# A change to a kernel

A Trainium2 kernel in raw Bass. Each change is traced through the code before it is run; then its result is given, and at the end why.

## The inputs

From the reference program:

~~~python
kernel_name = 'mk_seq_postln_d2_jaxref_r4_d9ccb4'
~~~

The reference program's inputs, by name, type and shape:

~~~text
L0_attn_x: float32 [4, 512, 512]
L0_attn_W_qkv: float32 [512, 3072]
L0_attn_W_out: float32 [2048, 512]
L0_attn_s: float32 [1, 8, 4]
L0_ffn_lut: float32 [16]
L0_ffn_gate_idx: int32 [1376, 512]
L0_ffn_up_idx: int32 [1376, 512]
L0_ffn_down_idx: int32 [512, 1376]
L1_attn_W_Q: float32 [32, 512, 64]
L1_attn_W_K: float32 [8, 512, 64]
L1_attn_W_V: float32 [8, 512, 64]
L1_attn_W_O: float32 [8, 64, 512]
L1_ffn_w_gate_up: float32 [4096, 512]
L1_ffn_w_proj: float32 [512, 2048]
~~~

## The kernel

This version passes the check below. Parts that the changes do not touch are left out, as marked.

~~~python
import itertools
from contextlib import ExitStack
import concourse.bass as bass
from concourse import mybir
ALU = mybir.AluOpType
ACT = mybir.ActivationFunctionType
AX = mybir.AxisListType
F32 = mybir.dt.float32
F32R = mybir.dt.float32r
BF16 = mybir.dt.bfloat16
U16 = mybir.dt.uint16
I32 = mybir.dt.int32
P = 128
B, L, D = 4, 512, 512
KT = D // P
# ... lines 16 to 25 left out
INTER = 1376
IT = (INTER + P - 1) // P
LUT = 16
TW = 2 * KT * P + D
LUT_COLS = 2 * KT * INTER + IT * D
# ... lines 31 to 66 left out
FIRST_TILES = 3
LUT_CHUNKS_FIRST = -(-TW * FIRST_TILES // LC)
def lut_tiles(pairs, tile0):
    return [tuple(m[:] for m in tile0)] + [tuple(m[:, 0:TW] for m in pairs[it]) for it in range(1, FIRST_TILES)]
# ... lines 71 to 73 left out
UNITS = B * NKV
# ... lines 75 to 83 left out
def first_attention(s, pairs, tile0):
    nc = s.nc
    with ExitStack() as ctx:
# ... lines 87 to 184 left out
        tile_in = [sem(f"b_tile_in{i}") for i in range(FIRST_TILES)]
# ... lines 186 to 195 left out
        tiles = lut_tiles(pairs, tile0)
        norm, first_rows = s.norm, rows_of(s, 0)
        @block.sync
        def _(sp):
# ... lines 200 to 245 left out
            def load_tiles():
# ... lines 247 to 249 left out
                for it in range(FIRST_TILES):
                    sp.dma_start(tiles[it][1].bitcast(F32), lut_weights(s, it)).then_inc(tile_in[it], 16)
# ... lines 252 to 281 left out
        def _(pe):
            def turn_x(b, tiles=range(KT)):
                if tiles[0] == 0:
                    pe.wait_ge(x_in[b], 16)
                for kt in tiles:
# ... lines 287 to 314 left out
                                               spread[:, t, :, :].rearrange("p h d -> p (h d)"), s.ident[:])
                last.then_inc(rb_m, 1)
            def project_out(t, bank):
                tok = slice(P * t, P * (t + 1))
                mm3(nc, bank, [(o[0][:, p, tok], o[1][:, p, tok]) for p in range(NPAIR)],
                    [(wo[0][:, p, :], wo[1][:, p, :]) for p in range(NPAIR)]).then_inc(out_m, 1)
            def early_turn(g, b, st, before, this):
                u = B * g + b
                if st == 0 and this:
                    if before:
                        pe.wait_ge(o_norm, 2 * u - 1)
                    if b == 0 and before:
                        pe.wait_ge(raw_lo, 3 * g + 1)
                    project("q1", b, 0, 6)
                more = this and u + 1 < UNITS
                if st == 1 and more:
                    pe.wait_ge(rope_in, NBLOCK * u + 3)
                    if b == B - 1:
                        pe.wait_ge(raw_lo, 3 * g + 3)
                    project("kv", b + 1, 0, 4)
                if st == 2 and more:
                    project("kv", b + 1, 8, 12)
                if st == 3 and before:
                    if this:
                        pe.wait_ge(rope_in, NBLOCK * u + (4 if more else 3))
                    else:
# ... lines 341 to 348 stand in the diff
                    else:
                        pe.wait_ge(rope_in, NBLOCK * u + 4)
                    stand(s, pe)
                    transpose_v()
                if st == 5 and more:
                    project("q0", b + 1, 6, 12)
                if st in (6, 7) and before:
                    if this:
# ... lines 357 to 364 stand in the diff
                if st == 0 and this:
                    project("q1", b, 6, 12)
                if st == 1 and more:
                    project("kv", b + 1, 4, 8)
                if st == 4 and more:
                    pe.wait_ge(v_done, u + 2)
                    project("q0", b + 1, 0, 6)
                if st == 5 and before:
                    if more:
                        pe.wait_ge(rope_in, NBLOCK * u + 5)
                    elif this:
                        pe.wait_ge(o_norm, 2 * u)
                    if b == 1:
# ... lines 378 to 387 stand in the diff
                    else:
                        pe.wait_ge(rope_in, 5)
                    pe.wait_ge(spread_done, 2 * u + 1)
                    transpose_spread()
            def scores(g, b, st, before):
                u = B * g + b
                n = STEPS * u + st
                h, c = divmod(st, 2)
                if st == 0:
                    pe.wait_ge(stacked, 64 * (NBLOCK * u + 2))
                if st == 4:
                    pe.wait_ge(stacked, 64 * (NBLOCK * u + 3))
                if before or st >= 2:
                    pe.wait_ge(s_free, n - 1)
                banks = [2 * (st % 2) + i for i in range(2)]
                tiles = [2 * c + i for i in range(2)]
                for bank, t in zip(banks, tiles):
                    nc.tensor.matmul(s.S[:, bank, :], qs[:, h, P * t:P * (t + 1)], kh[:, b % 2, :],
                                     start=True, stop=False)
                for bank, t in zip(banks, tiles):
                    lo = max(0, t - 1) * P
                    nc.tensor.matmul(s.S[:, bank, lo:(t + 1) * P], ident_bf[:],
                                     window[:, 2 * P - ((t + 1) * P - lo):2 * P], start=False, stop=False)
                for bank, t in zip(banks, tiles):
                    last = nc.tensor.matmul(s.S[:, bank, :], qs[:, h, P * t:P * (t + 1)], kl[:, b % 2, :],
# ... lines 413 to 476 left out
        def _(pool):
# ... lines 478 to 484 left out
            def rope_rest(r, rows):
                pool.wait_ge(rope_hi, r + 1)
                nc.gpsimd.tensor_tensor(rope_l[rows, :], rope_x[rows, :], rope_h[rows, :].bitcast(F32),
                                        ALU.subtract).then_inc(rope_lo, 1)
# ... lines 489 to 502 left out
            def o_rest(pair, p):
                pool.wait_ge(o_hi, pair + 1)
                nc.gpsimd.tensor_tensor(o[1][:, p, :], o32[:], o[0][:, p, :].bitcast(F32),
                                        ALU.subtract).then_inc(o_lo, 1)
# ... lines 507 to 520 left out
            def weight_rest(count, part, whi, wlo):
                pool.wait_ge(raw_hi, count)
                nc.gpsimd.tensor_tensor(wlo, part, whi.bitcast(F32), ALU.subtract).then_inc(raw_lo, 1)
            def unit(g, b, before, this):
                u = B * g + b
                more = this and u + 1 < UNITS
                full, half = slice(0, P), slice(0, HD)
                for st in range(STEPS):
# ... lines 529 to 538 left out
                        spread_out(2 * u - 1)
                    if st == 1 and not this:
                        tile_rest(2)
                    if st == 1 and this:
                        for i in (1, 2):
                            candidate(u, i)
                            put_candidate(b, i)
                    if st == 2 and more and b == B - 1:
                        weight_rest(3 * g + 4, raw_w[:, :, W_REST], wq[0][:, :, W_REST], wq[1][:, :, W_REST])
                    if st == 3 and more:
                        rotate(NBLOCK * u + 3, half)
                    if st == 3 and this:
                        candidate(u, 3)
                        put_candidate(b, 3)
                    if st == 3 and more:
                        rope_rest(NBLOCK * u + 3, half)
                    if st == 4:
                        if before:
                            o_rest(2 * u - 1, 1)
                        if this:
                            candidate(u, 4)
                            put_candidate(b, 4)
                    if st == 5 and this:
                        denominators(2 * u, 0)
                        candidate(u, 5)
                        put_candidate(b, 5)
# ... lines 565 to 577 stand in the diff
                        candidate(u, 7)
                        put_candidate(b, 7)
                        if b == 0:
                            weight_rest(3 * g + 2, raw_o, wo[0][:], wo[1][:])
                        if not more:
                            tile_rest(1)
            def tile_rest(it):
                pool.wait_ge(tile_hi, it + 1)
                hi, lo = tiles[it]
                nc.gpsimd.tensor_tensor(lo, lo.bitcast(F32), hi.bitcast(F32), ALU.subtract).then_inc(tile_lo, 1)
            weight_rest(1, raw_w, wq[0][:], wq[1][:])
            pool.wait_ge(const_in, 16 * 5)
            rotate(0, slice(0, HD))
            rope_rest(0, slice(0, HD))
            pool.wait_ge(rope_lo, 1)
            for count in (rope_cos, rope_sin, rope_r, rope_lo):
                pool.sem_inc(count, 1)
            pool.wait_ge(lut_diff, 1)
            for b in range(B):
                unit(0, b, b > 0, True)
            for g in range(1, NKV):
                for b in range(B):
                    unit(g, b, True, True)
            unit(NKV, 0, True, False)
        @block.scalar
        def _(act):
# ... lines 604 to 658 left out
            def weight_split(count, part, whi):
                act.wait_ge(raw_in, 16 * count)
                nc.scalar.copy(whi, part).then_inc(raw_hi, 1)
            def unit(g, b, before, this):
                u = B * g + b
                more = this and u + 1 < UNITS
                full, half = slice(0, P), slice(0, HD)
                for st in range(STEPS):
                    late = this if st >= 5 else before
                    if this if st >= 1 else before:
                        negated_maximum(g, b, st)
                    if st % 2 and late:
                        if before or st > 5:
                            low_half(g, b, st)
                        else:
                            low_half_first(g, b, st)
                    if this if st >= 3 else before:
                        j = STEPS * u + st - 3
                        for i in range(2):
                            act.wait_ge(t_ready, 2 * j + 1 + i)
                            nc.scalar.copy(pT[0][:, i, :], s.T[:, i, :]).then_inc(t_hi, 1)
                    if st == 0 and before:
                        o_split(2 * u - 2, 0)
                    if st == 2 and more:
                        rope_evacuate(NBLOCK * u + 3, None)
                    if st == 4 and before:
                        o_split(2 * u - 1, 1)
                    if st == 5 and more:
                        rope_evacuate(NBLOCK * u + 4, u + 2)
# ... lines 688 to 697 stand in the diff
                        continue
                    if st == 0:
# ... lines 700 to 707 stand in the diff
                        rope_split(NBLOCK * u + 4, full)
                    if st == 7 and b == 0:
                        if before:
                            act.wait_ge(out_m, QT * u)
                        weight_split(2 * g + 2, raw_o, wo[0][:])
                    if st == 5 and b == 2 and g + 1 < NKV:
                        act.wait_ge(rope_m, NBLOCK * u + 5)
                        weight_split(2 * g + 3, raw_w[:, :, W_FIRST], wq[0][:, :, W_FIRST])
                    if st == 1 and b == B - 1 and g + 1 < NKV:
                        act.wait_ge(rope_m, NBLOCK * u + 3)
                        weight_split(2 * g + 3, raw_w[:, :, W_REST], wq[0][:, :, W_REST])
            def tile_split(it):
                act.wait_ge(tile_in[it], 16)
                hi, lo = tiles[it]
                nc.scalar.copy(hi, lo.bitcast(F32)).then_inc(tile_hi, 1)
            def turned_high(b, which=range(KT)):
                for kt in which:
                    n = KT * b + kt
                    act.wait_ge(xt_ready, n + 1)
                    nc.scalar.copy(xT_hi[kt][:, L * b:L * (b + 1)], turn_banks[n % nturn]).then_inc(xt_hi, 1)
            turned_high(0, (0, 1))
            weight_split(1, raw_w, wq[0][:])
            turned_high(0, (2, 3))
            act.wait_ge(const_in, 16 * 5)
            nc.scalar.copy(window[:], rope_x[:, 0:2 * P]).then_inc(window_cast, 1)
            nc.scalar.copy(ident_bf[:], s.ident[:]).then_inc(window_cast, 1)
# ... lines 734 to 752 left out
        def _(dve):
# ... lines 754 to 794 left out
                nc.vector.tensor_tensor(xt, xt, bank, ALU.add).then_inc(x_added, 1)
            def rope_swap(r, rows):
                dve.wait_ge(rope_in, r + 1)
                stand(s, dve)
                nc.vector.stream_shuffle(rope_s[rows, :], rope_x[rows, :], SWAP16).then_inc(rope_sh, 1)
            def v_split(v_index, par):
                dve.wait_ge(v_m, v_index + 1)
                mv = s.M[:, 0:QT * HD].rearrange("p (t d) -> p t d", t=QT)
                nc.vector.tensor_copy(v[:, par, :, 0:HD], mv).then_inc(v_hi, 1)
                dve.wait_ge(v_hi, v_index + 1)
                nc.vector.tensor_tensor(v[:, par, :, HD:P], mv, v[:, par, :, 0:HD].bitcast(F32),
                                        ALU.subtract).then_inc(v_done, 1)
            def unit(g, b, before, this):
                u = B * g + b
                more = this and u + 1 < UNITS
                full, half = slice(0, P), slice(0, HD)
                for st in range(STEPS):
                    if st % 2 and (this if st >= 5 else before):
                        add_halves(g, b, st)
                    if st == 4 and more:
                        v_split(u + 1, (b + 1) % 2)
                    if this if st >= 3 else before:
                        for i in range(2):
                            dve.wait_ge(t_hi, 2 * (STEPS * u + st - 3) + 1 + i)
                            nc.vector.tensor_tensor(pT[1][:, i, :], s.T[:, i, :], pT[0][:, i, :].bitcast(F32),
                                                    ALU.subtract).then_inc(t_lo, 1)
# ... lines 821 to 832 stand in the diff
                        if before:
                            dve.wait_ge(nm_ready, STEPS * u)
                            stand(s, dve)
                        nc.vector.tensor_scalar(nsink_g[:], sink[:, bass.ds(GQ * g, GQ)], -1.0, None,
                                                ALU.mult).then_inc(sink_done, 1)
                    if st == 1 and before:
                        reciprocals(2 * u - 1)
                    if st == 5 and this:
# ... lines 841 to 848 stand in the diff
                        select(u - 1, 6)
                    if st == 0 and this:
                        rope_swap(NBLOCK * u + 2, full)
# ... lines 852 to 859 stand in the diff
                    if st == 1:
                        take_bit(1)
                    if st == 2:
                        if more:
                            rope_swap(NBLOCK * u + 3, half)
                        select(u, 1)
                    if st == 3:
                        take_bit(2)
                    if st == 4:
                        select(u, 2)
                        take_bit(3)
                    if st == 5:
                        if more:
                            rope_swap(NBLOCK * u + 4, full)
                        select(u, 3)
                    if st == 6:
                        select(u, 4)
                    if st == 7:
                        select(u, 5)
                        if more:
                            take_bit0(u + 1, b + 1)
            def x_first(t):
                return s.x[:, t, :]
            def turned_low(b, which=range(KT)):
                for kt in which:
                    n = KT * b + kt
                    cols = slice(L * b, L * (b + 1))
                    dve.wait_ge(xt_hi, n + 1)
                    nc.vector.tensor_tensor(xT_lo[kt][:, cols], turn_banks[n % nturn], xT_hi[kt][:, cols].bitcast(F32),
                                            ALU.subtract).then_inc(xt_lo, 1)
# ... lines 890 to 904 left out
            nc.vector.tensor_tensor(first_l, first_x, first_h.bitcast(F32), ALU.subtract).then_inc(first_lo, 1)
# ... lines 906 to 908 left out
            nc.vector.tensor_tensor(lut_step[:], ends[:, :, 1], ends[:, :, 0], ALU.subtract).then_inc(lut_diff, 1)
# ... lines 910 to 934 left out
def norm_stats(s, n, x_of, b, dve, half=None):
    nc = s.nc
    tiles = range(QT) if half is None else range(QT // 2 * half, QT // 2 * (half + 1))
    for t in tiles:
        nc.vector.bn_stats(n.stats[:, t, :], x_of(t)).then_inc(n.stats_done, 1)
    for t in tiles:
# ... lines 941 to 946 left out
def norm_apply(s, n, x_of, xn, b, dve, half=None):
    nc = s.nc
    if half != 1:
        dve.wait_ge(n.dev_done, b + 1)
        nc.vector.reciprocal(n.rstd[:], n.dev[:]).then_inc(n.rstd_done, 1)
        dve.wait_ge(n.rstd_done, b + 1)
    for t in range(QT) if half is None else range(QT // 2 * half, QT // 2 * (half + 1)):
        nc.vector.tensor_scalar(xn[:, t, :], x_of(t), n.mv[:, t, 0:1], n.rstd[:, t:t + 1],
                                ALU.subtract, ALU.mult).then_inc(n.xn_done, 1)
def norm_vector(s, n, x_of, xn, b, dve):
    norm_stats(s, n, x_of, b, dve)
    norm_apply(s, n, x_of, xn, b, dve)
NORM_IT = 3
def norm_between(s, n, xn, b, dve, step, x_of=None):
    x_of = x_of or (lambda t: s.x[:, QT * (b % B) + t, :])
    if step in (0, 1):
        norm_stats(s, n, x_of, b, dve, step)
    if step in (3, 4):
        norm_apply(s, n, x_of, xn, b, dve, step - 3)
def rows_of(s, b):
    return s.x[:, QT * (b % B):QT * (b % B + 1), :]
def norm_scalar(s, n, b, act):
    act.wait_ge(n.var_done, b + 1)
    s.nc.scalar.activation(n.dev[:], n.var[:], ACT.Sqrt).then_inc(n.dev_done, 1)
def transpose_tensor(s, n, xn, b, pe, tiles=range(KT)):
    nc = s.nc
    pe.wait_ge(n.xn_done, QT * b + QT)
    for kt in tiles:
        if kt >= 2:
            pe.wait_ge(n.t_lo, KT * b + kt - 1)
        for t in range(QT):
            last = nc.tensor.transpose(s.T[:, kt % 2, P * t:P * (t + 1)], xn[:, t, P * kt:P * (kt + 1)], s.ident[:])
        last.then_inc(n.t_ready, 1)
def transpose_scalar(s, n, xT, b, act, tiles=range(KT)):
    for kt in tiles:
        act.wait_ge(n.t_ready, KT * b + kt + 1)
        s.nc.scalar.copy(xT[0][:, kt, :], s.T[:, kt % 2, :]).then_inc(n.t_hi, 1)
def transpose_vector(s, n, xT, b, dve, tiles=range(KT)):
    for kt in tiles:
        dve.wait_ge(n.t_hi, KT * b + kt + 1)
# ... lines 987 to 995 stand in the diff
    return list(range(PIECES_FROM[n], PIECES_FROM[n + 1])) if 0 <= n < len(PIECES_PER) else []
WQ_PIECES = 8
WQ_COLS = KT * D // WQ_PIECES
def first_ffn(s, pairs, tile0, wq_sum):
    nc = s.nc
    spare = [[m[:, TW:] for m in pair] for pair in pairs[0:FIRST_TILES]]
    with ExitStack() as ctx:
        sb = lambda name, shape, dt=F32: ctx.enter_context(nc.sbuf_tensor(name, shape, dt))
        sem = lambda name: s.semaphore(name)
        n, xT = s.norm, s.xT
        rest = [sb(f"d_w_{m}", [P, LUT_COLS - FIRST_TILES * TW], F32R) for m in ("hi", "lo")]
        wq_part = sb("d_wq_part", [P, WQ_COLS])
        silu = sb("d_silu", [P, L])
        h = [[spare[1 + i][m] for i in range(2)] for m in range(2)]
        q_raw = [sb(f"d_q_raw{i}", [P, QP]) for i in range(4)]
        q_w = sb("d_q_w", [P, Q_SLOTS, QP], BF16)
        q_abs = sb("d_q_abs", [P, Q_SLOTS, QP], BF16)
        q_scale = sb("d_q_scale", [P, QP], BF16)
        q_t = sb("d_q_t", [P, 2, QP], BF16)
        blocks = sb("d_blocks", [P, P], BF16)
        w_in = [sem(f"d_w_in{i}") for i in range(IT - FIRST_TILES)]
        w_hi = sem("d_w_hi")
        w_lo = sem("d_w_lo")
        gate_ready = sem("d_gate_ready")
        up_ready = sem("d_up_ready")
# ... lines 1021 to 1027 left out
        blocks_cast = sem("d_blocks_cast")
# ... lines 1029 to 1041 left out
        tiles = lut_tiles(pairs, tile0)
        for it in range(FIRST_TILES, IT):
            c = TW * (it - FIRST_TILES)
            tiles.append(tuple(m[:, c:c + (2 * KT * width(it) + D)] for m in rest))
        @block.sync
        def _(sp):
            def load(it):
                sp.dma_start(tiles[it][1].bitcast(F32), lut_weights(s, it)).then_inc(w_in[it - FIRST_TILES], 16)
            sp.dma_start(q_raw[0][:, 0:P], s.blocks_d).then_inc(blocks_in, 16)
            s.clear_old(sp)
            sp.wait_ge(blocks_cast, 1)
# ... lines 1053 to 1062 left out
            for q in range(Q_PIECES):
                for it in range(FIRST_TILES, IT):
                    if pieces_of(0, it - FIRST_TILES)[1] == q:
# ... lines 1066 to 1073 left out
                i = (q - pieces_of(1, 0)[0]) // 2
                if q % 2 == 0 and 0 <= i < WQ_PIECES * (GQ - 1):
                    load_wq(i)
            for q in range(Q_PIECES - 3, Q_PIECES):
                store(q)
            for i in range(2):
                sp.wait_ge(q_out[i], 16 * (Q_PIECES // 2))
        @block.tensor
        def _(pe):
            def batch(b):
                def project(out, base, it):
                    w = width(it)
                    whi, wlo = tiles[it]
                    cols = [(base * KT + kt) * w for kt in range(KT)]
                    return mm3(nc, out, [(whi[:, c:c + w], wlo[:, c:c + w]) for c in cols],
                               [(xT[0][:, kt, :], xT[1][:, kt, :]) for kt in range(KT)])
                def finish(it):
                    whi, wlo = tiles[it]
                    k, c = width(it), 2 * KT * width(it)
                    pe.wait_ge(h_lo, IT * b + it + 1)
                    for t in range(QT):
                        tok = slice(P * t, P * (t + 1))
                        last = mm3(nc, s.S[:, t, :], [(h[0][it % 2][0:k, tok], h[1][it % 2][0:k, tok])],
                                   [(whi[0:k, c:c + D], wlo[0:k, c:c + D])], it == 0, it == IT - 1)
                    last.then_inc(down_done, 1)
                def sums(pieces):
# ... lines 1100 to 1105 stand in the diff
                pe.wait_ge(n.t_lo, KT * b + KT)
                for it in range(IT):
                    w = width(it)
                    pieces = pieces_of(b, it - 1)
                    if b == 0 and it >= FIRST_TILES:
                        pe.wait_ge(w_lo, it - FIRST_TILES + 1)
                    project(s.T[0:w, it % 2, :], 0, it).then_inc(gate_ready, 1)
                    sums(pieces[0:1])
                    pe.wait_ge(h_done, IT * b + it)
                    project(s.O[0:w, :], 1, it).then_inc(up_ready, 1)
                    sums(pieces[1:2])
                    if it == 1:
                        pe.wait_ge(x_added, QT * b)
                    if it == IT - 1:
                        pe.wait_ge(silu_done, IT * b + IT)
                        transpose_tensor(s, n, rows_of(s, b + 1), b + 1, pe, (0, 1))
                    if it >= 1:
                        finish(it - 1)
# ... lines 1124 to 1140 stand in the diff
                pool.wait_ge(wq_part_in, 16 * (i + 1))
                if i >= WQ_PIECES:
                    pool.wait_ge(wq_added, i)
                nc.gpsimd.tensor_tensor(wq_sum[:, cols], wq_sum[:, cols], wq_part[:], ALU.add).then_inc(wq_added, 1)
        @block.scalar
        def _(act):
            def weight_split(it):
                whi, wlo = tiles[it]
                act.wait_ge(w_in[it - FIRST_TILES], 16)
                nc.scalar.copy(whi, wlo.bitcast(F32)).then_inc(w_hi, 1)
            act.wait_ge(blocks_in, 16)
            nc.scalar.copy(blocks[:], q_raw[0][:, 0:P]).then_inc(blocks_cast, 1)
            def batch(b):
                for it in range(IT):
                    w = width(it)
                    act.wait_ge(gate_ready, IT * b + it + 1)
                    if IT * b + it > 0:
                        act.wait_ge(h_lo, IT * b + it)
                    nc.scalar.activation(silu[0:w, :], s.T[0:w, it % 2, :], ACT.Silu).then_inc(silu_done, 1)
                    act.wait_ge(h_done, IT * b + it + 1)
                    nc.scalar.copy(h[0][it % 2][0:w, :], silu[0:w, :]).then_inc(h_hi, 1)
                    if it == IT - 1:
                        transpose_scalar(s, n, xT, b + 1, act)
                    for q in pieces_of(b, it):
                        act.wait_ge(q_in[q % 4], 16 * (q // 4 + 1))
                        if q >= Q_SLOTS:
                            act.wait_ge(q_done, q - Q_SLOTS + 1)
                        nc.scalar.copy(q_w[:, q % Q_SLOTS, :], q_raw[q % 4][:])
# ... lines 1169 to 1181 stand in the diff
                                            ALU.mult, ALU.max).then_inc(q_scaled, 1)
                def quantise(q):
                    par = q % 2
                    a, t = q_abs[:, q % Q_SLOTS, :], q_t[:, par, :]
                    dve.wait_ge(q_scaled, q + 1)
                    if q >= 2:
                        dve.wait_ge(q_out[par], 16 * (q // 2))
                    nc.vector.scalar_tensor_tensor(t, q_scale[:], 0.5 + 2.0 ** -9, a,
                                                   ALU.mult, ALU.is_lt).then_inc(q_step, 1)
                    dve.wait_ge(q_step, 4 * q + 1)
                    nc.vector.tensor_tensor(t, t, q_scale[:], ALU.mult).then_inc(q_step, 1)
                    dve.wait_ge(q_step, 4 * q + 2)
                    nc.vector.tensor_tensor(t, t, a, ALU.subtract).then_inc(q_step, 1)
                    dve.wait_ge(q_step, 4 * q + 3)
                    nc.vector.tensor_tensor(t, t, a, ALU.add).then_inc(q_step, 1)
                    dve.wait_ge(q_step, 4 * q + 4)
                    nc.vector.scalar_tensor_tensor(t.bitcast(U16), q_w[:, q % Q_SLOTS, :].bitcast(U16), 0x8000, t.bitcast(U16),
                                                   ALU.bitwise_and, ALU.bitwise_or).then_inc(q_done, 1)
                for it in range(IT):
                    w = width(it)
                    pieces = pieces_of(b, it - 1)
                    for q in pieces[0:1]:
                        scale(q)
                        quantise(q)
                    dve.wait_ge(silu_done, IT * b + it + 1)
                    dve.wait_ge(up_ready, IT * b + it + 1)
                    nc.vector.tensor_tensor(silu[0:w, :], silu[0:w, :], s.O[0:w, :], ALU.mult).then_inc(h_done, 1)
                    for q in pieces[1:2]:
                        scale(q)
                    dve.wait_ge(h_hi, IT * b + it + 1)
                    nc.vector.tensor_tensor(h[1][it % 2][0:w, :], silu[0:w, :], h[0][it % 2][0:w, :].bitcast(F32),
                                            ALU.subtract).then_inc(h_lo, 1)
                    if it == IT - 1:
                        transpose_vector(s, n, xT, b + 1, dve, (0, 1))
                    for q in pieces[1:2]:
                        quantise(q)
# ... lines 1218 to 1224 stand in the diff
                    xt = s.x[:, QT * b + t, :]
                    nc.vector.tensor_tensor(xt, xt, s.S[:, t, :], ALU.add).then_inc(x_added, 1)
            for b in range(B):
                batch(b)
E_STEPS = 2 * NKV
E_ALL = B * E_STEPS
E_PAIRS = NKV // 2
E_SLOTS = 6
E_PROJECTIONS = {s: ("qkv"[s % 3], 1 + s // 3) for s in range(9)} | {11: ("q", 4), 12: ("k", 4), 13: ("v", 4)}
E_TURNED = {8: ("c", 0), 9: ("a", 1), 10: ("a", 3)}
E_OUTS = {9: 0, 10: 1, 14: 2, 15: 3}
def e_projection(n):
    if not 0 <= n < E_ALL or n % E_STEPS not in E_PROJECTIONS:
        return None
    name, j = E_PROJECTIONS[n % E_STEPS]
    g = E_PAIRS * (n // E_STEPS) + j
    return (name, g) if g < B * E_PAIRS else None
def e_turned(n, place):
    b, st = divmod(n, E_STEPS)
    if b >= B:
        return None
    if st == 9 and place == "c":
        return b + 1, 2
    at = E_TURNED.get(st)
    return (b + 1, at[1]) if at and at[0] == place else None
def e_out(n):
    b, st = divmod(n, E_STEPS)
# ... lines 1252 to 1255 left out
def second_attention(s, w, pool_of_rows):
    nc = s.nc
    with ExitStack() as ctx:
        sb = lambda name, shape, dt=F32: ctx.enter_context(nc.sbuf_tensor(name, shape, dt))
        sem = lambda name: s.semaphore(name)
        n_, xT = s.norm, s.xT
# ... lines 1262 to 1282 left out
        w_hi = sem("e_w_hi")
        w_lo = [sem(f"e_w_lo_{x}") for x in "qkvo"]
# ... lines 1285 to 1317 left out
        def _(sp):
# ... lines 1319 to 1328 left out
            sp.wait_ge(w_lo[1], 1)
# ... lines 1330 to 1343 left out
        def _(pe):
            freed = []
            def project(name, g, first, last, bank):
# ... lines 1347 to 1353 left out
                products = [(w[a][:, i, kt, cols], xT[x][:, kt, :]) for kt in range(KT) for a, x in ((0, 0), (0, 1), (1, 0))]
# ... lines 1355 to 1363 left out
            def turn_x(b, kt):
                pe.wait_ge(n_.xn_done, QT * (B + b + 1))
                pe.wait_ge(*freed.pop())
                for t in range(QT):
                    last = nc.tensor.transpose(s.M[:, P * t:P * (t + 1)], rows_of(s, b)[:, t, P * kt:P * (kt + 1)],
# ... lines 1369 to 1386 left out
            def project_out(b, t, bank):
                tok = slice(P * t, P * (t + 1))
                if b == 0:
                    pe.wait_ge(w_lo[3], 1)
# ... lines 1391 to 1394 left out
            def scores(n):
# ... lines 1396 to 1403 left out
                tiles = [(s.S[:, 2 * c + i, :], 2 * c + i) for i in range(2)]
                for bank, t in tiles:
# ... lines 1406 to 1408 left out
                for bank, t in tiles:
# ... lines 1410 to 1465 left out
            for name, bank in (("q", s.M[:]), ("k", s.O[:]), ("v", s.S[:, 3, :])):
                freed.clear()
                pe.wait_ge(w_lo["qkv".index(name)], 1)
# ... lines 1469 to 1476 left out
        def _(pool):
            def qk_rest(r):
                pool.wait_ge(qk_hi, r + 1)
                nc.gpsimd.tensor_tensor(lo[:], m32, hi[:].bitcast(F32), ALU.subtract).then_inc(qk_lo, 1)
# ... lines 1481 to 1486 left out
            def o_rest(g):
                pool.wait_ge(o_hi, g + 1)
                nc.gpsimd.tensor_tensor(o[1][:, g % E_SLOTS, :], o32[:, g % 2, :],
                                        o[0][:, g % E_SLOTS, :].bitcast(F32), ALU.subtract).then_inc(o_lo, 1)
# ... lines 1491 to 1501 left out
        def _(act):
# ... lines 1503 to 1518 left out
            def turned_high(b, kt, bank):
                act.wait_ge(n_.t_ready, KT * (B + b) + kt + 1)
                nc.scalar.copy(xT[0][:, kt, :], bank).then_inc(n_.t_hi, 1)
# ... lines 1522 to 1524 left out
            def exponentials(m):
# ... lines 1526 to 1531 left out
                if c == 0 and head < 2:
                    act.wait_ge(w_lo[2 if head else 3], 1)
# ... lines 1534 to 1553 left out
            def weight_split(i):
                act.wait_ge(w_in[i - 1], 16)
                nc.scalar.copy(w[0][:, i], probs[:, (i - 1) % 2]).then_inc(w_hi, 1)
            nc.scalar.copy(w[0][:, 0].rearrange("p k n -> p (k n)"), wq_sum[:]).then_inc(w_hi, 1)
# ... lines 1558 to 1585 left out
        def _(dve):
# ... lines 1587 to 1589 left out
            def turned_low(b, kt, bank):
                dve.wait_ge(n_.t_hi, KT * (B + b) + kt + 1)
                nc.vector.tensor_tensor(xT[1][:, kt, :], bank, xT[0][:, kt, :].bitcast(F32),
                                        ALU.subtract).then_inc(n_.t_lo, 1)
            def v_split(g):
# ... lines 1595 to 1600 left out
                nc.vector.tensor_tensor(v[:, g % 2, :, :, HD:P], mv, v[:, g % 2, :, :, 0:HD].bitcast(F32),
                                        ALU.subtract).then_inc(v_done, 1)
# ... lines 1603 to 1629 left out
            def norm(b, st):
                x_of = lambda t: rows_of(s, b)[:, t, :]
                if st in (0, 1):
                    norm_stats(s, n_, x_of, B + b, dve, st)
                if st in (4, 5):
                    norm_apply(s, n_, x_of, rows_of(s, b), B + b, dve, st - 4)
            def weight_rest(i):
                dve.wait_ge(w_hi, i + 1)
                nc.vector.tensor_tensor(w[1][:, i], probs[:, (i - 1) % 2], w[0][:, i].bitcast(F32),
                                        ALU.subtract).then_inc(w_lo[i], 1)
            dve.wait_ge(w_hi, 1)
            nc.vector.tensor_tensor(w[1][:, 0].rearrange("p k n -> p (k n)"), wq_sum[:],
                                    w[0][:, 0].rearrange("p k n -> p (k n)").bitcast(F32), ALU.subtract).then_inc(w_lo[0], 1)
# ... lines 1643 to 1647 left out
            weight_rest(1)
            weight_rest(2)
            v_split(0)
            weight_rest(3)
            dve.wait_ge(consts, 5)
            for n in range(E_ALL + 4):
# ... lines 1654 to 1656 left out
                if 0 <= n - 3 < E_ALL:
                    for i in range(2):
                        dve.wait_ge(t_hi, 2 * (n - 3) + 1 + i)
                        nc.vector.tensor_tensor(pT[1][:, i, :], s.T[:, i, :], pT[0][:, i, :].bitcast(F32),
                                                ALU.subtract).then_inc(t_lo, 1)
# ... lines 1662 to 1675 left out
                if b < B:
                    norm(b + 1, st)
# ... lines 1678 to 1680 left out
def last_ffn(s, w):
    nc = s.nc
    with ExitStack() as ctx:
        sb = lambda name, shape, dt=F32: ctx.enter_context(nc.sbuf_tensor(name, shape, dt))
        sem = lambda name: ctx.enter_context(nc.semaphore(name))
        n, xT = s.norm, s.xT
# ... lines 1687 to 1732 left out
        def _(pe):
            def batch(b, after):
                def project(out, col):
                    for kt in range(KT):
                        lhs = w[:, col + P * kt:col + P * (kt + 1)]
                        nc.tensor.matmul(out, lhs, xT[0][:, kt, :], start=kt == 0, stop=False)
                        last = nc.tensor.matmul(out, lhs, xT[1][:, kt, :], start=False, stop=kt == KT - 1)
# ... lines 1740 to 1750 left out
                for it in range(HT):
# ... lines 1752 to 1758 left out
                    if after and it == HT - 1:
                        pe.wait_ge(silu_done, HT * b + HT)
                        transpose_tensor(s, n, rows_of(s, b + 1), 2 * B + b + 1, pe, (0, 1))
                    if it >= 1:
                        finish(it - 1)
                if after:
                    transpose_tensor(s, n, rows_of(s, b + 1), 2 * B + b + 1, pe, (2, 3))
# ... lines 1766 to 1794 left out
        def _(act):
# ... lines 1796 to 1798 left out
            def batch(b, before, after):
                for it in range(HT):
# ... lines 1801 to 1806 left out
                    if it == NORM_IT + 1:
# ... lines 1808 to 1811 left out
                if after:
                    transpose_scalar(s, n, xT, 2 * B + b + 1, act)
# ... lines 1814 to 1823 left out
        def _(dve):
            nc.vector.memset(ones[:], 1.0).then_inc(ones_done, 1)
            def batch(b, before, after):
                for it in range(HT):
# ... lines 1828 to 1833 left out
                    nc.vector.tensor_tensor(h[1][:, it % 2, :], h32[:, it % 2, :], h[0][:, it % 2, :].bitcast(F32),
                                            ALU.subtract).then_inc(h_lo, 1)
                    if after:
                        norm_between(s, n, rows_of(s, b + 1), 2 * B + b + 1, dve, it - NORM_IT)
                    if before:
                        norm_between(s, n2, y, b - 1, dve, it - NORM_IT, lambda t: y[:, t, :])
                if after:
                    transpose_vector(s, n, xT, 2 * B + b + 1, dve)
# ... lines 1842 to 1858 left out
def build(nc, a, out):
    with ExitStack() as ctx:
# ... lines 1861 to 1870 left out
        s.S = ctx.enter_context(nc.psum_tensor("S", [P, QT, L], F32))
# ... lines 1872 to 1876 left out
        with ExitStack() as kept:
            pair = lambda c, name, cols: [c.enter_context(nc.sbuf_tensor(f"{name}_{m}", [P, cols], F32R))
                                          for m in ("hi", "lo")]
            s.norm = Norm(nc, kept, "x")
            turned = pair(kept, "xT_0", KT * L)
            s.xT = [m[:].rearrange("p (k n) -> p k n", k=KT) for m in turned]
            with ExitStack() as inner:
                s.wq_sum = wq_sum = inner.enter_context(nc.sbuf_tensor("wq_sum", [P, KT * D], F32))
                with ExitStack() as c:
                    pairs = [turned] + [pair(c, f"xT_{kt}", B * L) for kt in range(1, FIRST_TILES)]
# ... lines 1887 to 1900 left out
def _lay_out(i):
# ... lines 1902 to 1915 left out
    down = np.zeros((IT * P, D), np.int32)
    down[0:INTER] = i["L0_ffn_down_idx"].T
    parts = []
    for it in range(IT):
# ... lines 1920 to 1925 left out
    tiles = lambda m: m.reshape(KT, P, -1).transpose(1, 0, 2)
    wq = i["L1_attn_W_Q"].reshape(NKV, GQ, D, HD).transpose(1, 2, 0, 3).reshape(GQ, D, NKV * HD)
    a["w_q"] = np.stack([tiles(m) for m in wq])
    for name, of in (("w_k", "L1_attn_W_K"), ("w_v", "L1_attn_W_V")):
        a[name] = tiles(i[of].transpose(1, 0, 2).reshape(D, NKV * HD))
    a["w_o"] = tiles(i["L1_attn_W_O"].reshape(NKV * HD, D))
    gu = tiles(i["L1_ffn_w_gate_up"].T).reshape(P, KT, 2, HT, P).transpose(0, 3, 2, 1, 4).reshape(P, HT, -1)
# ... lines 1933 to 1959 left out
~~~

## The check

Each version is built for the chip and then run in the instruction-level simulator with its race detector on. The run must end, and the outputs must be finite and agree with the reference within bounds. A version can fail by a data race, a semaphore race, a deadlock, NaN or inf, wrong values, a read of memory that it has not written, or a refusal by the build. The simulator fills memory that was never written with NaN and refuses most reads of bytes that still belong to an earlier tile. The race detector takes semaphore waits and drains, with what follows from them, as order. Queue order serves between TensorE's matmuls and transposes, except in the row-tile case below; on another engine it does not order a compute instruction's write after an earlier compute instruction's read, whatever the distance. It also counts as data races, when nothing orders them, two engines on one PSUM bank and 32-partition quadrant, reads included; two matmuls from different row tiles of one tiling mode into one bank and quadrant; and two Pool instructions in which different Q7 cores both read or both write the same 16 partitions, the cores being counted from each operand's start partition. A wait on an engine's compute instruction covers its earlier compute instructions. Most reads of SBUF or PSUM bytes last written under another tensor's name are refused, padding included.

## Change 1, to the kernel above

~~~diff
--- before.py
+++ after.py
@@ -341,8 +341,6 @@
                         pe.wait_ge(o_norm, 2 * u - 1)
                     pe.wait_ge(spread_done, 2 * u)
                     transpose_spread()
-                if st == 3 and not this:
-                    transpose_tensor(s, norm, first_rows, 0, pe, (0, 1))
                 if st == 4 and more:
                     if before:
                         pe.wait_ge(o_norm, 2 * u)
@@ -357,8 +355,6 @@
                         pe.wait_ge(x_added, QT * (u - 1) + (1 if st == 6 else 3))
                     t = {6: 1, 7: 3}[st]
                     project_out(t, s.M[:] if this else s.S[:, t, :])
-                if st == 6 and not this:
-                    transpose_tensor(s, norm, first_rows, 0, pe, (2, 3))
             def late_turn(g, b, st, before, this):
                 u = B * g + b
                 more = this and u + 1 < UNITS
@@ -378,10 +374,14 @@
                         pe.wait_ge(raw_lo, 3 * g + 2)
                     pe.wait_ge(o_lo, 2 * u)
                     project_out(0, s.M[:] if this else s.S[:, 0, :])
+                    if not this:
+                        transpose_tensor(s, norm, first_rows, 0, pe, (0, 1))
                 if st == 6 and before:
                     if this:
                         pe.wait_ge(x_added, QT * (u - 1) + 2)
                     project_out(2, s.M[:] if this else s.S[:, 2, :])
+                    if not this:
+                        transpose_tensor(s, norm, first_rows, 0, pe, (2, 3))
                 if st == 7 and this:
                     if before:
                         pe.wait_ge(x_added, QT * u)
@@ -565,13 +565,13 @@
                         spread_out(2 * u)
                         if more:
                             rotate(NBLOCK * u + 4, full)
-                        else:
-                            tile_rest(0)
                     if st == 6 and this:
                         if more:
                             rope_rest(NBLOCK * u + 4, full)
                         candidate(u, 6)
                         put_candidate(b, 6)
+                        if not more:
+                            tile_rest(0)
                         if b == 2 and g + 1 < NKV:
                             weight_rest(3 * g + 3, raw_w[:, :, W_FIRST], wq[0][:, :, W_FIRST], wq[1][:, :, W_FIRST])
                     if st == 7 and this:
@@ -688,10 +688,9 @@
                     if this if st >= 1 else before:
                         exponentials(g, b, st, before)
                     if not this:
-                        if st == 0:
+                        if st == 1:
                             norm_scalar(s, norm, 0, act)
-                            tile_split(2)
-                        if st == 3:
+                        if st == 5:
                             transpose_scalar(s, norm, s.xT, 0, act, (0, 1))
                         if st == 6:
                             transpose_scalar(s, norm, s.xT, 0, act, (2, 3))
@@ -700,8 +699,8 @@
                         rope_evacuate(NBLOCK * u + 2, None)
                     if st == 1:
                         rope_split(NBLOCK * u + 2, full)
-                    if st in (4, 6) and not more:
-                        tile_split(st // 2 - 2)
+                    if st >= 5 and not more:
+                        tile_split(st - 5)
                     if st == 3 and more:
                         rope_split(NBLOCK * u + 3, half)
                     if st == 6 and more:
@@ -821,12 +820,10 @@
                     if st == 3 and before:
                         normalise(2 * u - 1)
                     if st == 3 and not this:
-                        transpose_vector(s, norm, s.xT, 0, dve, (0, 1))
+                        norm_apply(s, norm, x_first, first_rows, 0, dve, 1)
                     if st in (6, 7) and before:
                         t = {6: 1, 7: 3}[st]
                         add_output(u - 1, b - 1, t, s.M[:] if this else s.S[:, t, :])
-                    if st == 6 and not this:
-                        transpose_vector(s, norm, s.xT, 0, dve, (2, 3))
                     if this:
                         maximum(g, b, st)
                     if st == 0 and b == 0 and this:
@@ -841,8 +838,12 @@
                         reciprocals(2 * u)
                     if st == 5 and before:
                         add_output(u - 1, b - 1, 0, s.M[:] if this else s.S[:, 0, :])
+                        if not this:
+                            transpose_vector(s, norm, s.xT, 0, dve, (0, 1))
                     if st == 6 and before:
                         add_output(u - 1, b - 1, 2, s.M[:] if this else s.S[:, 2, :])
+                        if not this:
+                            transpose_vector(s, norm, s.xT, 0, dve, (2, 3))
                     if st == 7 and this:
                         normalise(2 * u)
                     if st == 0 and before:
@@ -852,8 +853,8 @@
                     if st == 0 and before:
                         select(u - 1, 7)
                     if not this:
-                        if st in (1, 2):
-                            norm_apply(s, norm, x_first, first_rows, 0, dve, st - 1)
+                        if st == 2:
+                            norm_apply(s, norm, x_first, first_rows, 0, dve, 0)
                         continue
                     if st in (2, 3) and not more:
                         norm_stats(s, norm, x_first, 0, dve, st - 2)
@@ -987,9 +988,10 @@
         s.nc.vector.tensor_tensor(xT[1][:, kt, :], s.T[:, kt % 2, :], xT[0][:, kt, :].bitcast(F32),
                                   ALU.subtract).then_inc(n.t_lo, 1)
 Q_SLOTS = 3
-THREE = (1, 5, 8)
+FIRST_NORM = {0: 0, 1: 1, 8: 3, 9: 4}
+THREE = (1, 4, 7, 9)
 D_QUIET = 2
-PIECES_PER = [2 + (n % IT in THREE) for n in range(B * IT - D_QUIET)]
+PIECES_PER = [2 + (n == 0 or n >= IT and n % IT in THREE) for n in range(B * IT - D_QUIET)]
 PIECES_FROM = [0] + list(itertools.accumulate(PIECES_PER))
 def pieces_of(b, it):
     n = IT * b + it
@@ -1100,6 +1102,8 @@
                     for q in pieces:
                         if q > 0:
                             pe.wait_ge(q_scaled, q)
+                        else:
+                            pe.wait_ge(blocks_cast, 1)
                         pe.wait_ge(q_cast, q + 1)
                         nc.tensor.matmul(s.M[:, 0:QP], blocks[:], q_abs[:, q % Q_SLOTS, :],
                                          start=True, stop=True).then_inc(q_sum, 1)
@@ -1124,17 +1128,10 @@
                     sums(pieces[2:])
                 transpose_tensor(s, n, rows_of(s, b + 1), b + 1, pe, (2, 3))
                 finish(IT - 1)
-            pe.wait_ge(blocks_cast, 1)
             for b in range(B):
                 batch(b)
         @block.gpsimd
         def _(pool):
-            def weight_rest(it):
-                whi, wlo = tiles[it]
-                pool.wait_ge(w_hi, it - FIRST_TILES + 1)
-                nc.gpsimd.tensor_tensor(wlo, wlo.bitcast(F32), whi.bitcast(F32), ALU.subtract).then_inc(w_lo, 1)
-            for it in range(FIRST_TILES, IT):
-                weight_rest(it)
             pool.wait_ge(wq_in, 16)
             for i in range(WQ_PIECES * (GQ - 1)):
                 cols = slice(WQ_COLS * (i % WQ_PIECES), WQ_COLS * (i % WQ_PIECES + 1))
@@ -1169,13 +1166,17 @@
                         nc.scalar.activation(q_abs[:, q % Q_SLOTS, :], q_raw[q % 4][:], ACT.Abs).then_inc(q_cast, 1)
                     if b == 0 and FIRST_TILES <= it + 2 < IT:
                         weight_split(it + 2)
-                    if it == NORM_IT + 1:
+                    if it == (NORM_IT + 1 if b else 2):
                         norm_scalar(s, n, b + 1, act)
             for b in range(B):
                 batch(b)
         @block.vector
         def _(dve):
             def batch(b):
+                def weight_rest(it):
+                    whi, wlo = tiles[it]
+                    dve.wait_ge(w_hi, it - FIRST_TILES + 1)
+                    nc.vector.tensor_tensor(wlo, wlo.bitcast(F32), whi.bitcast(F32), ALU.subtract).then_inc(w_lo, 1)
                 def scale(q):
                     dve.wait_ge(q_sum, q + 1)
                     nc.vector.tensor_scalar(q_scale[:], s.M[:, 0:QP], 1.0 / GROUP, QUANT_MIN,
@@ -1218,7 +1219,12 @@
                     for q in pieces[2:]:
                         scale(q)
                         quantise(q)
-                    norm_between(s, n, rows_of(s, b + 1), b + 1, dve, it - NORM_IT)
+                    if b == 0:
+                        if FIRST_TILES <= it + 2 < IT:
+                            weight_rest(it + 2)
+                        norm_between(s, n, rows_of(s, 1), 1, dve, FIRST_NORM.get(it))
+                    else:
+                        norm_between(s, n, rows_of(s, b + 1), b + 1, dve, it - NORM_IT)
                 transpose_vector(s, n, xT, b + 1, dve, (2, 3))
                 dve.wait_ge(down_done, IT * b + IT)
                 for t in range(QT):
~~~

### Trace

1. The hunks in order.
- PE early turn: the tail transposes of the first rows (into `s.T`) leave st 3 and early st 6.
- PE late turn: they enter st 5 after `project_out(0)` and st 6 after `project_out(2)`.
- Pool: `tile_rest(0)` goes from st 5 to st 6.
- ACT: `norm_scalar` goes from tail st 0 to st 1. `transpose_scalar(0,1)` goes from st 3 to st 5. The tile splits become 0, 1, 2 at st 5, 6, 7 of the last unit.
- DVE: `norm_apply` halves go to tail st 2 and 3. `transpose_vector` follows `add_output` at st 5 and 6.
- `PIECES_PER` and `FIRST_NORM` change.
- FFN PE: the `blocks_cast` wait moves into `sums`.
- FFN: `weight_rest` goes from Pool to DVE; the batch 1 norm steps move to it 0, 1, 8, 9, with `norm_scalar` at it 2.

2. Tile splits. Does `tile_hi` still name the right tile? ACT now splits 0, 1, 2 in order, and `tile_rest(it)` waits `tile_hi >= it + 1`. Pool runs 0 at st 6, 1 at st 7, 2 at tail st 1, needing 1, 2, 3. The old order was also 0, 1, 2. `tile_split(2)` now comes at last-unit st 7, earlier than before, and writes columns 0:1536 of `xT_2` hi (TW = 2*4*128 + 512). Those are batches 0 to 2; the last unit projects batch 3, columns from 1536. It also waits `tile_in[2]`, whose DMA is issued directly after tile 1's in one loop, and that DMA overwrites the same columns of the lo half. The waits ahead of the loop are left out, but tile 1 leaned on them at st 6 already. No new hang: the three DMAs have no wait between them in the printed loop.

3. Tail norm. DVE half 0 at st 2 waits `dev_done`, set by ACT at st 1, which waits `var_done` from the `norm_stats` of st 2 and 3 of the previous unit. ACT's st 1 copies need other engines' work of that step or earlier steps only. Half 1 at st 3 uses `rstd`, already awaited in half 0. Total `xn_done` is 4, as `transpose_tensor` wants (QT*0 + 4).

4. Can PE overwrite `s.T` while a probability tile is still being read? The last such reads are at st 2 (`j = 8u - 1`): ACT, then DVE after `t_hi`. DVE's st 3 `norm_apply` follows them, and a wait on a compute instruction covers the engine's earlier compute instructions, so `xn_done >= 4` orders both.

5. Tail cycle check.
- PE late st 5: `project_out(0)` waits `o_lo`, set by Pool at st 4; then transposes 0, 1.
- ACT st 5 waits `t_ready` 1, 2; DVE st 5 adds output 0, then waits `t_hi` 1, 2 and gives `t_lo` 1, 2.
- PE early st 6 projects tile 1; late st 6 projects tile 2, then transposes 2, 3 behind `t_lo` 1 and 2, both met.
- DVE st 6 adds tiles 1 and 2, then subtracts transposes 2, 3; PE reaches tile 3 at st 7.
Every arrow points backwards. The output banks are `s.S[:, t, :]`, apart from `s.T`.

6. Pieces. The old total is 84 + 12 = 96. The new one has 42 entries: one extra at n = 0, four each for batches 1 and 2, three for batch 3 (its it 9 would be n = 42, outside the range). That is 12, total 96 again. `pieces_of(1, 0)[0]` becomes 23. In the `load_wq` rule q = 22 gives -1 and q = 24 gives 0, then consecutive values, with 24 of them (four heads per group, as `scores` shows) ending at q = 70 < 96.

7. Tile loads in SP: `pieces_of(0, it - 3)[1]` gives q = 1, 4, 6, ..., 16 for tiles 3 to 10. The loop's inner waits are left out; the final loop shows that stores lag by three. At q = 16 piece 13 (n = 6) would be stored, quantised by DVE at it 7, while ACT needs tile 10 at it 8.

8. `weight_rest` on DVE. At the end of it 1 it handles tile 3 and waits `w_hi >= 1`; ACT splits tile 3 at the end of its own it 1. PE at it 3 wants `w_lo >= 1`. Last: it 8, tile 10, `w_hi >= 8`; PE it 10 wants 8. Could ACT be blocked before the split by `q_done`? Its pieces at it 0 (0, 1, 2) have no slot wait. At it 1, pieces 3 and 4 need `q_done` 1 and 2, and DVE quantises 0, 1, 2 in it 1 ahead of `weight_rest`. At it 8, pieces 17, 18 need 15, 16, while DVE has quantised 15 and 16 there. No loop. The in-place write to `wlo` follows ACT's read through `w_hi`. Both inputs start at partition 0, so the Trainium skill's VectorE page on inputs in different quadrants raises no hazard.

9. Three pieces at it 9 of batches 1 and 2 are consumed at it 10, beside the transposes. PE: sums of the first two, transposes 0, 1, `finish(9)`, third sum, transposes 2, 3. The third sum needs `q_scaled` of the second, which DVE does before `h_lo`, and its cast, which ACT did at it 9. DVE's `transpose_vector(0,1)` needs ACT's copies, which need only the first PE transposes. ACT waits for transposes 2, 3 afterwards; PE gets there without ACT's next pieces. This closes.

10. Batch 1 norm. DVE rewrites `n.mv` and `n.stats` at it 0. Is the earlier read of `n.mv` by tail `norm_apply` ordered before it, given that queue order does not cover a write after a read? The tail's `t_hi` wait follows ACT, which followed PE's `t_ready`, which followed `xn_done >= 4`. The stats readers precede `var_done`, then `dev_done`, which DVE awaited. `norm_scalar` at ACT it 2 needs DVE it 1. `norm_apply` at it 8, 9 precedes PE's it 10 wait for `xn_done` 8. `FIRST_NORM.get(2)` is None, which matches neither tuple.

11. Removed PE wait. `sums` first sees q = 0 at it 1 and waits `blocks_cast` there, before reading `blocks`. The it 0 projections into `s.T` are behind `n.t_lo >= 4`, which covers the tail's DVE reads; tiles 0 to 2 are behind Pool's earlier `tile_rest` through `o_lo`. `finish(0)` into `s.S` waits `h_lo`, a later DVE instruction than the last `add_output`.

12. No fault is found. The riskiest new access is DVE's in-place subtraction on `wlo`, closed by `dve.wait_ge(w_hi, it - FIRST_TILES + 1)` and PE's `w_lo` wait. Residual doubt lies with the left-out SP waits. The forecast is a pass.

Verdict before the run: it passes the check (chance of passing: 86 in 100).

### Result

The version passed the check.

## Why change 1 passed

A near version deadlocked:

~~~text
DeadlockException: Deadlock detected!
simulate(): machine quiescent with 5 timeline(s) still parked — deadlock:
  Core 0: SP is stuck at I-21393 (EventSemaphore, just before kernel.py:1058): d_q_done (Sem202) is 95 and must be >= 96. Everything found on this core that adds to it has run; DVE I-25783 (TensorScalarPtr, kernel.py:1199) is the last in program order.
  Core 0: DVE is stuck at I-25812 (EventSemaphore, just before kernel.py:1647): barrier_Pool_Activation_PE_DVE_SP_release (Sem97) is 0 and must be >= 1. PL I-25817 (EventSemaphore, just before kernel.py:1486) would add 4, but comes 1 instruction after I-25816, where PL is stuck; 2 more instructions would add to it.
[cut]
~~~

From that version to this one:

~~~diff
--- before.py
+++ after.py
@@ -992,5 +992,5 @@
 THREE = (1, 4, 7, 9)
 D_QUIET = 2
-PIECES_PER = [2 + (n >= IT and n % IT in THREE) for n in range(B * IT - D_QUIET)]
+PIECES_PER = [2 + (n == 0 or n >= IT and n % IT in THREE) for n in range(B * IT - D_QUIET)]
 PIECES_FROM = [0] + list(itertools.accumulate(PIECES_PER))
 def pieces_of(b, it):
~~~

The change could most easily have broken in the schedule of quantisation pieces. IT is 11, so `range(B * IT - D_QUIET)` has 42 entries and a base of 84 pieces. The old `THREE = (1, 5, 8)` added 12, which makes 96.

The new residues count only from `n >= IT`. They add n = 12, 15, 18, 20, then 23, 26, 29, 31, then 34, 37, 40. Residue 9 of the last batch would be n = 42, outside the range, so this gives 11. The term `n == 0 or` supplies the twelfth, and the total is 96 again.

The near version lacks only that term and schedules 95. Its message fits: SP is parked because `d_q_done` "is 95 and must be >= 96", and everything found that adds to it has run. `pieces_of` never hands out q = 95, so DVE never quantises it. SP's last `store(q)` in `range(Q_PIECES - 3, Q_PIECES)` likely holds that wait, since its body is left out. DVE, parked at a barrier, follows from this.

The rule comes from code and message: a wait for 96 needs 96 scheduled increments. The extra piece at n = 0 is safe. Pieces 0, 1, 2 fill the three slots without a `q_done` wait, and DVE quantises all three in it 1 before `weight_rest(3)`.

The trace in hindsight. Step 6 decided it: it recounted 84 + 12 = 96 and noticed that n = 42 falls outside the range. The near run confirms the required 96, whose constant `Q_PIECES` is not printed. Steps 8 and 9 rightly close the slot waits around the moved `weight_rest` and the three pieces at it 9. 

Step 2 rested on the left-out waits ahead of the tile DMAs, and step 7 on left-out SP waits, with a store lag of three inferred from the final loop. The pass settles both doubts for the simulator, not for a chip (not run).

To carry over. When a table that spreads a fixed number of work items over loop trips is reshaped, add up its entries, with the cut-off at the end of the range, against the count that the final waits require. Then check that a trip with an extra item has a free slot.
